# A change to a kernel

A Trainium2 kernel in raw Bass. Each change is traced through the code before it is run; then its result is given, and at the end why.

## The inputs

From the reference program:

~~~python
kernel_name = 'mk_macaron_d1_jaxref_r4_7463c1'
~~~

The reference program's inputs, by name, type and shape:

~~~text
L0_attn_x: float32 [4, 1024, 256]
L0_attn_Wq: float32 [256, 256]
L0_attn_bq: float32 [256]
L0_attn_Wk: float32 [256, 256]
L0_attn_bk: float32 [256]
L0_attn_Wv: float32 [256, 256]
L0_attn_bv: float32 [256]
L0_attn_Wo: float32 [256, 256]
L0_attn_bo: float32 [256]
L0_attn_J_attn: float32 [16, 16, 16]
L0_attn_lambda_attn: float32 []
L0_ffn_Wg: float32 [256, 8]
L0_ffn_W_in: float32 [8, 256, 1024]
L0_ffn_W_out: float32 [8, 512, 256]
~~~

## The kernel

This version passes the check below. Parts that the changes do not touch are left out, as marked.

~~~python
from contextlib import ExitStack
import concourse.bass as bass
from concourse import mybir
F32 = mybir.dt.float32
F32R = mybir.dt.float32r
BF16 = mybir.dt.bfloat16
I32 = mybir.dt.int32
ALU = mybir.AluOpType
ACT = mybir.ActivationFunctionType
AX = mybir.AxisListType
P = 128
BATCH, SEQ, D = 4, 1024, 256
TOK = BATCH * SEQ
NT = TOK // P
KD = D // P
EXP, TOPK, FF = 8, 2, 512
CAP = 1280
ST = CAP // P
KF = FF // P
ROW = D + 1
NOWHERE = 1 << 20
LN_EPS = 1e-5
CHUNKS = [(0, 512), (512, 512), (1024, 256)]
# ... lines 24 to 29 stand in the diff
            self.step_sems[name] = self.sem(name)
        return self.step_sems[name]
    def part(self, eng):
        eng.sem_inc(self.step_sem("parted"), 1)
    def sb(self, name, shape, dt=F32, ctx=None):
# ... lines 35 to 40 stand in the diff
        return [self.sem(f"{prefix}_{n}") for n in names.split()]
def chain(kit, eng, sem):
    def link(ins):
        kit.steps[sem] = kit.steps.get(sem, 0) + 1
        ins.then_inc(kit.step_sem(sem), 1)
        eng.wait_ge(kit.step_sem(sem), kit.steps[sem])
    return link
def constants(kit):
    nc = kit.nc
    c = {
        "ident": kit.sb("ident", [P, P]),
# ... lines 52 to 63 left out
HP = 32
PACK = 6 * HD
KT = SEQ // P
QC = 512
def build_constants(kit, c, x_dram):
    nc = kit.nc
    x_in, = kit.sems("const", "x_in")
    rank_i = kit.sb("rank_i", [P, EXP], I32)
    with nc.Block() as block:
        @block.sync
        def _(sp):
            xv = x_dram.rearrange("(t p) d -> p t d", p=P)
            for q in range(4):
                n = NT // 4
                sp.dma_start(c["x"][:, q * n * D:(q + 1) * n * D].rearrange("p (t d) -> p t d", d=D),
                             xv[:, q * n:(q + 1) * n, :]).then_inc(x_in, 16)
            sp.wait_ge(x_in, 64)
        @block.gpsimd
        def _(pool):
            link = chain(kit, pool, "pool_step")
            for name, v in (("ident", 0.0), ("ident_bf", 0.0), ("before_bf", 1.0), ("ones_bf", 1.0),
                            ("mask", 0.0)):
                link(nc.gpsimd.memset(c[name][:], v))
            for name in ("ident", "ident_bf"):
                link(nc.gpsimd.affine_select(out=c[name][:], in_=c[name][:], compare_op=ALU.not_equal, fill=1.0,
                                             base=0, pattern=[[-1, P]], channel_multiplier=1))
            link(nc.gpsimd.affine_select(out=c["before_bf"][:], in_=c["before_bf"][:], compare_op=ALU.is_ge, fill=0.0,
                                         base=-1, pattern=[[1, P]], channel_multiplier=-1))
            link(nc.gpsimd.affine_select(out=c["mask"][:, QC - P:], in_=c["mask"][:, QC - P:], compare_op=ALU.is_ge,
                                         fill=MASKED, base=0, pattern=[[-1, P]], channel_multiplier=1))
            link(nc.gpsimd.iota(rank_i[:], pattern=[[-1, EXP]], base=EXP, channel_multiplier=0))
            link(nc.gpsimd.tensor_copy(c["rank"][:], rank_i[:]))
def rstd_of(nc, link, mean, rstd, stats, tmp, root_ready, act_ready):
# ... lines 97 to 99 left out
    link(nc.vector.tensor_scalar(mean, mean, 0.5, None, ALU.mult))
    link(nc.vector.tensor_tensor(a, me, mo, ALU.subtract))
    link(nc.vector.tensor_tensor(a, a, a, ALU.mult))
    link(nc.vector.tensor_tensor(b, qe, qo, ALU.add))
    link(nc.vector.tensor_scalar(b, b, 1.0 / D, LN_EPS, ALU.mult, ALU.add))
    nc.vector.scalar_tensor_tensor(ve, a, 0.25, b, ALU.mult, ALU.add).then_inc(root_ready, 1)
    nc.vector.wait_ge(act_ready, 1)
    link(nc.vector.reciprocal(a, rstd))
    link(nc.vector.tensor_tensor(b, a, a, ALU.mult))
# ... lines 109 to 115 stand in the diff
        sb = lambda n, s, dt=F32: kit.sb(f"r{r}_{n}", s, dt, ctx)
        ps = lambda n, s: kit.ps(f"r{r}_{n}", s, ctx)
        wg = sb("wg", [P, KD, EXP])
        blank = sb("blank", [P, ST * ROW])
        stats = sb("stats", [P, NT, 6])
# ... lines 121 to 123 left out
        rows = sb("rows", [P, NT * ROW])
        rows3 = rows[:].rearrange("p (t c) -> p t c", c=ROW)
        xnT = [sb(f"xnT{u}", [P, KD, P]) for u in range(2)]
        logits = sb("logits", [P, NT * EXP])
# ... lines 128 to 132 left out
        cum = sb("cum", [P, TOPK * NT * EXP])
        ahead = sb("ahead", [P, TOPK * NT * EXP])
# ... lines 135 to 137 left out
        dest_i = sb("dest_i", [P, TOPK * NT], I32)
        id_i = sb("id_i", [P, NT], I32)
        den = sb("den", [P, NT])
        tp = [ps(f"tp{u}", [P, KD, P]) for u in range(2)]
        lg_ps = [ps(f"lg{u}", [P, 512]) for u in range(2)]
        within_ps = ps("within", [P, TOPK * NT * EXP])
# ... lines 144 to 157 stand in the diff
                    sp.dma_start(disp[e * CAP:(e + 1) * CAP, :].rearrange("(p j) c -> p (j c)", p=P),
                                 blank[:]).then_inc(filled, 16)
                    n += 1
                if r == 0:
                    zero = blank[:].rearrange("p (j c) -> p j c", c=ROW)[:, 0:8, 0:D]
                    for q in range(TOPK * NT // 8):
                        sp.dma_start(ydram[q * 8 * P:(q + 1) * 8 * P, :].rearrange("(p j) c -> p j c", p=P),
                                     zero).then_inc(filled, 16)
                        n += 1
                sp.wait_ge(filled, 16 * n)
            @block.gpsimd
            def _(pool):
                nc.gpsimd.memset(blank[:], 0.0).then_inc(blank_ready, 1)
                pool.wait_ge(blank_ready, 1)
                nc.gpsimd.memset(blank[:].rearrange("p (j c) -> p j c", c=ROW)[:, :, D].bitcast(I32),
                                 NOWHERE).then_inc(blank_ready, 1)
                nc.gpsimd.iota(id_i[:], pattern=[[P, NT]], base=0, channel_multiplier=1).then_inc(ids_ready, 1)
                pool.wait_ge(routed, 1)
                pool.wait_ge(row_kept, NT + U)
                pool.wait_ge(filled, 16 * (EXP + (8 if r == 0 else 0)))
                for k, sent in enumerate((sent0, sent1)):
                    if k:
                        pool.wait_ge(ids_moved, 1)
                    for t in range(NT):
                        nc.gpsimd.indirect_dma_start(
                            disp, bass.IndirectOffsetOnAxis(ap=dest_i[:, k * NT + t:k * NT + t + 1], axis=0),
                            rows3[:, t, :], None, bounds_check=EXP * CAP - 1, oob_is_err=False).then_inc(sent, 16)
                pool.wait_ge(sent1, 16 * NT)
            @block.vector
            def _(dve):
                link = chain(kit, dve, "dve_step")
                with nc.vector.Fori(0, NT // U) as i:
                    for u in range(U):
                        t = i * U + u
                        nc.vector.bn_stats(stats[:].rearrange("p t s -> p (t s)")[:, bass.ds(t * 6, 6)],
                                           x[:, bass.ds(t * D, D)]).then_inc(stats_done, 1)
                dve.wait_ge(stats_done, NT)
# ... lines 195 to 244 left out
                link(nc.vector.tensor_scalar(dest[:], rk[:], -float(CAP), float(EXP * CAP + NOWHERE), ALU.mult, ALU.add))
                link(nc.vector.tensor_tensor(dest[:], dest[:], slot[:], ALU.add))
                link(nc.vector.scalar_tensor_tensor(dest[:], keep[:], -float(NOWHERE), dest[:], ALU.mult, ALU.add))
                link(nc.vector.tensor_copy(dest_i[:], dest[:].rearrange("p k t -> p (k t)")))
                dve.wait_ge(ids_ready, 1)
                ids = rows3[:, :, D].bitcast(I32)
                nc.vector.tensor_copy(ids, id_i[:]).then_inc(routed, 1)
                link(nc.vector.tensor_tensor(best[:], best[:], keep[:], ALU.mult))
                link(nc.vector.tensor_tensor(den[:], best[:, 0, :], best[:, 1, :], ALU.add))
                link(nc.vector.tensor_scalar(den[:], den[:], 1e-9, None, ALU.max))
                link(nc.vector.reciprocal(den[:], den[:]))
# ... lines 256 to 261 stand in the diff
            def _(act):
                act.wait_ge(root_ready, 1)
                nc.scalar.activation(rstd[:], tmp[2][:], ACT.Sqrt).then_inc(root_done, 1)
                act.sem_inc(logits_done, 2)
                with nc.scalar.Fori(0, NT // U) as i:
                    for u in range(U):
                        t = i * U + u
                        act.wait_ge(tposed, t + 1 + U)
                        act.wait_ge(logits_done, t + 1)
                        nc.scalar.copy(xnT[u % 2][:], tp[u % 2][:]).then_inc(xnT_ready, 1)
# ... lines 272 to 277 stand in the diff
                pe.sem_inc(lg_free, 2)
                pe.sem_inc(xnT_ready, 2)
                def transposes(t, u):
                    pe.wait_ge(normed, t + 1)
                    pe.wait_ge(xnT_ready, t + 1)
                    for k in range(KD):
                        last = nc.tensor.transpose(tp[u % 2][:, k, :], stage[u][:, k * P:(k + 1) * P], c["ident"][:])
                    last.then_inc(tposed, 1)
                def project(t, u):
                    pe.wait_ge(xnT_ready, t + 3)
                    pe.wait_ge(lg_free, t + 1)
                    for k in range(KD):
                        last = nc.tensor.matmul(lg_ps[u % 2][:, 0:EXP], xnT[u % 2][:, k, :], wg[:, k, :],
                                                start=(k == 0), stop=(k == KD - 1))
                    last.then_inc(logits_done, 1)
                with nc.tensor.Fori(0, NT // U) as i:
                    for u in range(U):
                        transposes(i * U + u, u)
                        if u:
                            project(i * U + u - 1, u - 1)
                    project(i * U + U - 1, U - 1)
# ... lines 299 to 313 stand in the diff
        hid = [sb(f"hid{u}", [P, 512]) for u in range(2)]
        h_hi = [sb(f"h_hi{u}", [P, KF, 512], F32R) for u in range(2)]
        h_lo = [sb(f"h_lo{u}", [P, KF, 512], F32R) for u in range(2)]
        res = [sb(f"res{u}", [P, D]) for u in range(4)]
        tp = ps("tp", [P, KD, 512])
        a_ps = [ps(f"a{u}", [P, 512]) for u in range(2)]
# ... lines 320 to 358 stand in the diff
                link = chain(kit, pool, "pool_step")
                for q in range(RB):
# ... lines 361 to 529 stand in the diff
    with ExitStack() as ctx:
        y = [kit.sb(f"c{r}_y{u}", [P, TOPK, U, D], F32, ctx) for u in range(2)]
        mixed, first, stored = kit.sems(f"c{r}", "mixed first stored")
        y_in = kit.sems(f"c{r}_y_in", "0 1")
        with nc.Block() as block:
            @block.sync
            def _(sp):
                yv = ydram.rearrange("(k t p) d -> p k t d", k=TOPK, p=P)
                sp.sem_inc(mixed, 2 * U)
                with nc.sync.Fori(0, NT // U // 2) as i:
                    for u in range(2):
                        s = i * 2 + u
                        sp.wait_ge(mixed, (s + 1) * U)
                        for k in range(TOPK):
                            sp.dma_start(y[u][:, k, :, :], yv[:, k, bass.ds(s * U, U), :]).then_inc(y_in[u], 16)
            @block.vector
            def _(dve):
                with nc.vector.Fori(0, NT // U // 2) as i:
                    for u in range(2):
                        s = i * 2 + u
                        dve.wait_ge(y_in[u], (i + 1) * 16 * TOPK)
                        for k in range(TOPK):
                            if k:
                                dve.wait_ge(first, (s + 1) * U)
                            for v in range(U):
                                t = s * U + v
                                xt = x[:, bass.ds(t * D, D)]
                                nc.vector.scalar_tensor_tensor(
                                    xt, y[u][:, k, v, :], gates[:].rearrange("p k t -> p (k t)")[:, bass.ds(t + k * NT, 1)],
                                    xt, ALU.mult, ALU.add).then_inc(mixed if k else first, 1)
            if out_dram is not None:
                @block.scalar
                def _(act):
                    ov = out_dram.rearrange("(t p) d -> p t d", p=P)
                    with nc.scalar.Fori(0, NT // U) as i:
                        act.wait_ge(mixed, (i + 3) * U)
                        act.dma_start(ov[:, bass.ds(i * U, U), :],
                                      x[:].rearrange("p (t d) -> p t d", d=D)[:, bass.ds(i * U, U), :]).then_inc(stored, 16)
                    act.wait_ge(stored, NT // U * 16)
def project(kit, c, w, packs, v_dram):
    nc, x = kit.nc, c["x"]
    U = QC // P
    with ExitStack() as ctx:
        sb = lambda n, s, dt=F32: kit.sb(f"q_{n}", s, dt, ctx)
# ... lines 574 to 577 left out
        NW = 3 * KD * D
        w_raw = sb("w_raw", [P, NW + KD * P])
        w_hi, w_lo = (sb(n, [P, NW + KD * P], F32R) for n in ("w_hi", "w_lo"))
# ... lines 581 to 589 left out
        tp = ps("tp", [P, KD, QC])
# ... lines 591 to 601 left out
        with nc.Block() as block:
            @block.sync
            def _(sp):
# ... lines 605 to 636 left out
            def _(pool):
                nc.gpsimd.memset(w_raw[:, NW:], 0.0).then_inc(j_zero, 1)
                nc.gpsimd.memset(vals[:], 0.0).then_inc(v_ready, 1)
                pool.wait_ge(v_ready, 1)
                nc.gpsimd.memset(vals[:, :, :, HD:HD + 1], 1.0).then_inc(v_ready, 1)
                with nc.gpsimd.Fori(0, 2 * BATCH) as i:
                    for g in range(KD):
                        for n, (name, hi, lo) in enumerate((("q", Q_HI, Q_LO), ("k", K_HI, K_LO), ("tk", TK_HI, TK_LO))):
                            pool.wait_ge(hi_done, i * 10 + g * 5 + (1, 3, 4)[n])
                            nc.gpsimd.tensor_tensor(pack[g][:, lo, :], full[name][g][:], pack[g][:, hi, :].bitcast(F32),
                                                    ALU.subtract).then_inc(pool_lo, 1)
            @block.vector
            def _(dve):
# ... lines 650 to 695 left out
            def _(act):
# ... lines 697 to 731 left out
                            last = nc.tensor.transpose(tp[:, k, u * P:(u + 1) * P], stage[u][:, k * P:(k + 1) * P], c["ident"][:])
# ... lines 733 to 759 left out
def attend(kit, c, packs, v_dram, o_dram, bo_dram):
# ... lines 761 to 771 left out
    UNITS = [(qt, part) for qt in range(KT) for part in range(1 + (qt >= 4))]
    NU = len(UNITS)
    with ExitStack() as ctx:
        sb = lambda n, s, dt=F32: kit.sb(f"a_{n}", s, dt, ctx)
# ... lines 776 to 788 left out
        o_ps = ps("o", [P, QC])
# ... lines 790 to 808 left out
        with nc.Block() as block:
# ... lines 810 to 860 left out
                def body(i, u, last):
                    g = i * NB + u
                    for s in range(NS):
                        for z, (kt, col, q0, w, lead) in enumerate(on_diagonal(s)):
                            if z == 0:
                                pool.wait_ge(weighed, 2 + g * NS * GH + (s + 1) * GH)
                                kit.part(pool)
                            block_w = wts[(u * NS + s) % 2][:, :, col:col + P]
                            nc.gpsimd.affine_select(out=block_w, in_=block_w, compare_op=ALU.is_ge, fill=0.0, base=0,
                                                    pattern=[[0, GH], [1, P]], channel_multiplier=-1).then_inc(cleared, 1)
# ... lines 871 to 893 left out
                def body(i, u, last):
                    g = i * NB + u
                    for s in range(NS):
                        for j in range(GH):
                            q = s * GH + j
                            if not last:
                                maxima(g + 1, q // 6, (2 * (q % 6), 2 * (q % 6) + 1))
# ... lines 901 to 904 left out
            def _(act):
# ... lines 906 to 917 left out
                def body(i, u, last):
# ... lines 919 to 938 left out
            def _(pe):
# ... lines 940 to 943 left out
                def max_unit(n, ub, h, z):
                    qt, part = UNITS[z]
                    m = n * GH * NU + h * NU + z
                    pe.wait_ge(max_read, m + 1)
                    bank = m_ps[m_b(h, z)]
                    width = (qt + 1) * P - part * QC if part or qt < 4 else QC
                    stream = max(width, 2 * P)
                    last = nc.tensor.matmul(bank[:, 0:stream], qp[ub][0:PACK, h, qt * P:(qt + 1) * P],
# ... lines 952 to 956 left out
                    nc.tensor.transpose(t_ps[0:KT, 0:P], tops[h % 2][:], c["ident"][:]).then_inc(turned, 1)
                def score(g, u, s, j):
# ... lines 959 to 963 left out
                    for kt, col, q0, w, lead in blocks:
                        at = ch * QC + q0
                        last = nc.tensor.matmul(s_ps[q % 2][:, col - lead:col + w], kp[u][:, j, kt * P:(kt + 1) * P],
                                                qp[u][:, j, at - lead:at + w], start=True, stop=True)
                    last.then_inc(scored, 1)
                def mix(g, u, s, blocks, done):
                    ch = STEPS[s][0]
                    for kt, col, q0, w, lead in blocks:
# ... lines 972 to 975 left out
                        for j in range(GH):
                            pe.wait_ge(weighed, 2 + g * NS * GH + s * GH + j + 1)
                            last = nc.tensor.matmul(o_ps[j * HP:(j + 1) * HP, q0:q0 + w], vg[u][:, kt, j, :],
# ... lines 979 to 982 left out
                def body(i, u, last):
# ... lines 984 to 986 left out
                    for s in range(NS):
                        for j in range(GH):
# ... lines 989 to 993 left out
                            if s and j % 2:
                                blocks = STEPS[s - 1][1]
                                cut = (len(blocks) + 1) // 2
                                part = blocks[:cut] if j == 1 else blocks[cut:]
                                if len(blocks) == 1:
                                    part = blocks if j == 3 else []
# ... lines 1000 to 1012 left out
def project_out(kit, c, o_dram, inv_dram, wo_dram):
    nc, x = kit.nc, c["x"]
    U = QC // P
    with ExitStack() as ctx:
# ... lines 1017 to 1025 left out
        with nc.Block() as block:
            @block.sync
            def _(sp):
# ... lines 1029 to 1046 left out
            def _(dve):
# ... lines 1048 to 1068 left out
            def _(pe):
                pe.wait_ge(wo_in, 16)
                pe.sem_inc(y_read, 2)
                with nc.tensor.Fori(0, BATCH) as b:
                    for half in range(2):
                        i = b * 2 + half
                        pe.wait_ge(averaged, i + 1 + 2)
                        for u in range(U):
                            t = i * U + u
                            pe.wait_ge(y_read, t + 1)
                            for k in range(KD):
                                last = nc.tensor.matmul(y_ps[u % 2][:, 0:D], mean[half][:, k, u * P:(u + 1) * P], wo[:, k, :],
                                                        start=(k == 0), stop=(k == KD - 1))
                            last.then_inc(y_done, 1)
def program(nc, x, w, out):
    with ExitStack() as ctx:
        kit = Kit(nc, ctx)
        c = constants(kit)
        gates = kit.sb("gates", [P, TOPK, NT])
        scratch = lambda name, shape: nc.dram_tensor(name, shape, F32, kind="Internal").ap()
        disp = [scratch(f"disp{r}", (EXP * CAP, ROW)) for r in range(2)]
        ydram = scratch("choice_rows", (TOPK * TOK, D))
        spare = scratch("spare", (4, P, 16))
        packs = scratch("packs", (8, BATCH, D, SEQ))
        v_dram = scratch("values", (BATCH * NG, KT, P, GH * HP))
        o_dram = scratch("attended", (BATCH * NG, P, SEQ))
# ... lines 1095 to 1102 stand in the diff
        attend(kit, c, packs, v_dram, o_dram, w["bo"])
        project_out(kit, c, o_dram, inv_dram, w["WoT"])
        mixture(1, out)
_NAMES = ["Wg", "W_in", "W_out", "WqT", "WkT", "WvT", "WoT", "bq", "bk", "bv", "bo", "J", "lam"]
def kernel(**inputs):
    import numpy as np
# ... lines 1109 to 1111 left out
    arrays = {"x": a("L0_attn_x").reshape(TOK, D), "Wg": a("L0_ffn_Wg"), "W_in": a("L0_ffn_W_in"), "W_out": a("L0_ffn_W_out"),
# ... lines 1113 to 1123 left out
~~~

## The check

Each version is built for the chip and then run in the instruction-level simulator with its race detector on. The run must end, and the outputs must be finite and agree with the reference within bounds. A version can fail by a data race, a semaphore race, a deadlock, NaN or inf, wrong values, a read of memory that it has not written, or a refusal by the build. The simulator fills memory that was never written with NaN and refuses most reads of bytes that still belong to an earlier tile. The race detector takes semaphore waits and drains, with what follows from them, as order. Queue order serves between TensorE's matmuls and transposes, except in the row-tile case below; on another engine it does not order a compute instruction's write after an earlier compute instruction's read, whatever the distance. It also counts as data races, when nothing orders them, two engines on one PSUM bank and 32-partition quadrant, reads included; two matmuls from different row tiles of one tiling mode into one bank and quadrant; and two Pool instructions in which different Q7 cores both read or both write the same 16 partitions, the cores being counted from each operand's start partition. A wait on an engine's compute instruction covers its earlier compute instructions. Most reads of SBUF or PSUM bytes last written under another tensor's name are refused, padding included.

## Change 1, to the kernel above

~~~diff
--- before.py
+++ after.py
@@ -24,6 +24,7 @@
 class Kit:
     def __init__(self, nc, ctx):
         self.nc, self.ctx = nc, ctx
+        self.kept = {}
         self.steps, self.step_sems = {}, {}
     def step_sem(self, name):
         if name not in self.step_sems:
@@ -35,6 +36,16 @@
         return (ctx or self.ctx).enter_context(self.nc.sbuf_tensor(name, shape, dt))
     def ps(self, name, shape, ctx=None, dt=F32):
         return (ctx or self.ctx).enter_context(self.nc.psum_tensor(f"{name}_psum", shape, dt))
+    def sems_again(self, prefix, names):
+        if prefix not in self.kept:
+            self.kept[prefix] = self.sems(prefix, names)
+        else:
+            with self.nc.Block() as block:
+                @block.sync
+                def _(sp):
+                    for sem in self.kept[prefix]:
+                        sp.sem_clear(sem)
+        return self.kept[prefix]
     def sem(self, name):
         return self.ctx.enter_context(self.nc.semaphore(name))
     def sems(self, prefix, names):
@@ -109,7 +120,17 @@
     link(nc.vector.tensor_tensor(b, b, ve, ALU.mult))
     link(nc.vector.tensor_scalar(b, b, -0.5, 1.5, ALU.mult, ALU.add))
     link(nc.vector.tensor_tensor(rstd, a, b, ALU.mult))
-def route(kit, c, r, wg_dram, disp, ydram, gates):
+NIN, NOUT = KD * 2 * FF, KF * D
+W_PARTS = [(z * NIN // 2, (z + 1) * NIN // 2) for z in range(2)] + [(NIN, NIN + NOUT)]
+def expert_weights(kit, ctx, r):
+    sb = lambda n, dt=F32: kit.sb(f"e{r}_{n}", [P, NIN + NOUT], dt, ctx)
+    return {"raw": sb("w_raw"), "hi": [sb(f"w_hi{u}", F32R) for u in range(2)], "lo": [sb(f"w_lo{u}", F32R) for u in range(2)]}
+def load_weights(eng, weights, w_in_dram, w_out_dram, e, sem):
+    eng.dma_start(weights["raw"][:, 0:NIN].rearrange("p (k f) -> p k f", k=KD),
+                  w_in_dram.rearrange("e (k p) f -> p (e k) f", p=P)[:, bass.ds(e * KD, KD), :]).then_inc(sem, 16)
+    eng.dma_start(weights["raw"][:, NIN:].rearrange("p (k d) -> p k d", k=KF),
+                  w_out_dram.rearrange("e (k p) d -> p (e k) d", p=P)[:, bass.ds(e * KF, KF), :]).then_inc(sem, 16)
+def route(kit, c, r, wg_dram, w_in_dram, w_out_dram, disp, ydram, gates, weights):
     nc, x = kit.nc, c["x"]
     U = 4
     with ExitStack() as ctx:
@@ -144,14 +165,16 @@
         total_ps = ps("total", [P, TOPK * NT * EXP])
         (wg_in, blank_ready, filled, stats_done, root_ready, root_done, normed, row_kept,
          tposed, xnT_ready, logits_done, lg_free, centred, powered, hot_ready, counted,
-         ids_ready, routed, sent0, ids_moved, sent1) = kit.sems(
-            f"r{r}", "wg_in blank_ready filled stats_done root_ready root_done normed row_kept "
+         ids_ready, routed, ids_moved, w_loaded, w_split, w_rest) = kit.sems_again(
+            "route", "wg_in blank_ready filled stats_done root_ready root_done normed row_kept "
             "tposed xnT_ready logits_done lg_free centred powered hot_ready counted "
-            "ids_ready routed sent0 ids_moved sent1")
+            "ids_ready routed ids_moved w_loaded w_split w_rest")
+        sent0, sent1 = kit.sems(f"r{r}_sent", "0 1")
         with nc.Block() as block:
             @block.sync
             def _(sp):
                 sp.dma_start(wg[:], wg_dram.rearrange("(k p) e -> p k e", p=P)).then_inc(wg_in, 16)
+                load_weights(nc.sync, weights, w_in_dram, w_out_dram, 0, w_loaded)
                 sp.wait_ge(blank_ready, 2)
                 n = 0
                 for e in range(EXP):
@@ -256,6 +279,9 @@
                 link(nc.vector.tensor_scalar(den[:], den[:], 0.5, None, ALU.mult))
                 for k in range(TOPK):
                     link(nc.vector.tensor_tensor(gates[:, k, :], best[:, k, :], den[:], ALU.mult))
+                dve.wait_ge(w_split, 1)
+                nc.vector.tensor_tensor(weights["lo"][0][:], weights["raw"][:], weights["hi"][0][:].bitcast(F32),
+                                        ALU.subtract).then_inc(w_rest, 1)
                 dve.wait_ge(sent0, 16 * NT)
                 nc.vector.tensor_scalar(ids, ids, TOK, None, ALU.add).then_inc(ids_moved, 1)
             @block.scalar
@@ -272,6 +298,8 @@
                         nc.scalar.copy(rows[:, bass.ds(t * ROW, D)], stage[u][:]).then_inc(row_kept, 1)
                 act.wait_ge(centred, 1)
                 nc.scalar.activation(prob[:], prob[:], ACT.Exp).then_inc(powered, 1)
+                act.wait_ge(w_loaded, 32)
+                nc.scalar.copy(weights["hi"][0][:], weights["raw"][:]).then_inc(w_split, 1)
             @block.tensor
             def _(pe):
                 pe.wait_ge(wg_in, 16)
@@ -299,15 +327,12 @@
                 pe.wait_ge(hot_ready, 1)
                 nc.tensor.matmul(within_ps[:], c["before_bf"][:], hot_bf[:], start=True, stop=True)
                 nc.tensor.matmul(total_ps[:], c["ones_bf"][:], hot_bf[:], start=True, stop=True).then_inc(counted, 1)
-def experts(kit, c, r, w_in_dram, w_out_dram, disp, ydram, spare):
+def experts(kit, c, r, w_in_dram, w_out_dram, disp, ydram, spare, weights):
     nc = kit.nc
     with ExitStack() as ctx:
         sb = lambda n, s, dt=F32: kit.sb(f"e{r}_{n}", s, dt, ctx)
         ps = lambda n, s: kit.ps(f"e{r}_{n}", s, ctx)
-        NIN, NOUT = KD * 2 * FF, KF * D
-        w_raw = sb("w_raw", [P, NIN + NOUT])
-        w_hi = [sb(f"w_hi{u}", [P, NIN + NOUT], F32R) for u in range(2)]
-        w_lo = [sb(f"w_lo{u}", [P, NIN + NOUT], F32R) for u in range(2)]
+        w_raw, w_hi, w_lo = weights["raw"], weights["hi"], weights["lo"]
         slots = [sb(f"slots{u}", [P, ST * ROW]) for u in range(2)]
         s_hi, s_lo = sb("s_hi", [P, KD, CAP], F32R), sb("s_lo", [P, KD, CAP], F32R)
         act_a = [sb(f"act_a{u}", [P, 512]) for u in range(2)]
@@ -320,39 +345,45 @@
         g_ps = [ps(f"g{u}", [P, 512]) for u in range(2)]
         o_ps = [ps(f"o{u}", [P, 512]) for u in range(2)]
         (w_loaded, w_split, w_rest, s_tposed, s_hi_done, s_lo_done, a_done, g_done, gelu_done, hid_done,
-         h_hi_done, h_lo_done, o_done, res_ready, slots_free) = kit.sems(
-            f"e{r}", "w_loaded w_split w_rest s_tposed s_hi_done s_lo_done a_done g_done gelu_done hid_done "
+         h_hi_done, h_lo_done, o_done, res_ready, slots_free) = kit.sems_again(
+            "experts", "w_loaded w_split w_rest s_tposed s_hi_done s_lo_done a_done g_done gelu_done hid_done "
             "h_hi_done h_lo_done o_done res_ready slots_free")
-        slots_in = kit.sems(f"e{r}_slots_in", "0 1")
+        slots_in = kit.sems_again("experts_slots_in", "0 1")
         y_sent = kit.sems(f"e{r}_y_sent", "0 1 2 3")
-        NC = len(CHUNKS)
+        NC, NW = len(CHUNKS), len(W_PARTS)
         w_in_at = lambda w, k, f: w[:, k * 2 * FF + f * P:k * 2 * FF + (f + 1) * P]
         w_out_at = lambda w, k: w[:, NIN + k * D:NIN + (k + 1) * D]
-        SPLIT0, HID0, O0, RES0, Y0 = 1, 2, 2 * ST, 2, 16
+        HID0, O0, RES0, Y0 = 2, 2 * ST, 2, 16
         RB = len(res)
         sent_in = lambda q, n: len([m for m in range(n) if m % RB == q])
         BODY = 2 * ST
         SENT = sent_in(0, BODY) * 16
         assert all(sent_in(q, BODY) * 16 == SENT for q in range(RB))
         m_ = lambda u, ci, f: (u * NC + ci) * KF + f
+        def in_turn(eng, body):
+            with eng.Fori(0, EXP // 2 - 1) as i:
+                body(i, 0, True)
+                body(i, 1, True)
+            body(EXP // 2 - 1, 0, True)
+            body(EXP // 2 - 1, 1, False)
         with nc.Block() as block:
             @block.sync
             def _(sp):
-                sp.sem_inc(w_rest, SPLIT0)
-                sp.sem_inc(slots_free, 2)
-                w_in_v = w_in_dram.rearrange("e (k p) f -> p (e k) f", p=P)
-                w_out_v = w_out_dram.rearrange("e (k p) d -> p (e k) d", p=P)
+                sp.sem_inc(w_rest, NW)
                 disp_v = disp.rearrange("(q j) c -> q (j c)", j=ST)
-                with nc.sync.Fori(0, EXP // 2) as i:
-                    for u in range(2):
-                        e = i * 2 + u
-                        sp.wait_ge(slots_free, e + 1)
-                        sp.dma_start(slots[u][:], disp_v[bass.ds(e * P, P), :]).then_inc(slots_in[u], 16)
-                        sp.wait_ge(w_rest, e + 1)
-                        sp.dma_start(w_raw[:, 0:NIN].rearrange("p (k f) -> p k f", k=KD),
-                                     w_in_v[:, bass.ds(e * KD, KD), :]).then_inc(w_loaded, 16)
-                        sp.dma_start(w_raw[:, NIN:].rearrange("p (k d) -> p k d", k=KF),
-                                     w_out_v[:, bass.ds(e * KF, KF), :]).then_inc(w_loaded, 16)
+                def load_slots(e, u):
+                    sp.dma_start(slots[u][:], disp_v[bass.ds(e * P, P), :]).then_inc(slots_in[u], 16)
+                def load_next(e, u, first=False):
+                    if not first:
+                        sp.wait_ge(slots_free, e)
+                    load_slots(e, u)
+                    sp.wait_ge(w_rest, e * NW)
+                    load_weights(nc.sync, weights, w_in_dram, w_out_dram, e, w_loaded)
+                load_slots(0, 0)
+                load_next(1, 1, first=True)
+                with nc.sync.Fori(0, EXP // 2 - 1) as i:
+                    load_next(i * 2 + 2, 0)
+                    load_next(i * 2 + 3, 1)
             @block.gpsimd
             def _(pool):
                 last_row = nc.gpsimd.to_reg(TOPK * TOK - 1)
@@ -361,169 +392,197 @@
                     link(nc.gpsimd.memset(res[q][:], 0.0))
                 for q in range(RB):
                     nc.gpsimd.dma_start(spare[q], res[q][:, 0:16]).then_inc(y_sent[q], Y0)
-                with nc.gpsimd.Fori(0, EXP // 2) as i:
-                    for u in range(2):
-                        e = i * 2 + u
-                        def rests(ci):
-                            n = CHUNKS[ci][1]
-                            for f in range(KF):
-                                m = e * NC * KF + ci * KF + f
-                                pool.wait_ge(h_hi_done, m + 1)
-                                hh = h_hi[(u * NC + ci) % 2][:, f, 0:n]
-                                nc.gpsimd.tensor_tensor(h_lo[(u * NC + ci) % 2][:, f, 0:n], hid[m_(u, ci, f) % 2][:, 0:n],
-                                                        hh.bitcast(F32), ALU.subtract).then_inc(h_lo_done, 1)
-                        def send(ci):
-                            c0, n = CHUNKS[ci]
-                            for j in range(c0 // P, (c0 + n) // P):
-                                pool.wait_ge(res_ready, e * ST + j + 1 + RES0)
-                                kit.part(pool)
-                                at = bass.IndirectOffsetOnAxis(
-                                    ap=slots[u][:, j * ROW + D:j * ROW + D + 1].bitcast(I32), axis=0)
-                                nc.gpsimd.indirect_dma_start(ydram, at, res[(u * ST + j) % RB][:], None,
-                                                             bounds_check=last_row,
-                                                             oob_is_err=False).then_inc(y_sent[(u * ST + j) % RB], 16)
-                        pool.wait_ge(w_split, e + 1)
-                        nc.gpsimd.tensor_tensor(w_lo[u][:], w_raw[:], w_hi[u][:].bitcast(F32),
-                                                ALU.subtract).then_inc(w_rest, 1)
-                        rests(0)
-                        rests(1)
-                        send(0)
-                        rests(2)
-                        send(1)
-                        send(2)
-                        for q in range(RB):
-                            pool.wait_ge(y_sent[q], Y0 + i * SENT + sent_in(q, (u + 1) * ST) * 16)
-                        pool.sem_inc(slots_free, 1)
+                def body(i, u, more):
+                    e = i * 2 + u
+                    def rests(ci):
+                        n = CHUNKS[ci][1]
+                        for f in range(KF):
+                            m = e * NC * KF + ci * KF + f
+                            pool.wait_ge(h_hi_done, m + 1)
+                            hh = h_hi[(u * NC + ci) % 2][:, f, 0:n]
+                            nc.gpsimd.tensor_tensor(h_lo[(u * NC + ci) % 2][:, f, 0:n], hid[m_(u, ci, f) % 2][:, 0:n],
+                                                    hh.bitcast(F32), ALU.subtract).then_inc(h_lo_done, 1)
+                    def send(ci):
+                        c0, n = CHUNKS[ci]
+                        for j in range(c0 // P, (c0 + n) // P):
+                            pool.wait_ge(res_ready, e * ST + j + 1 + RES0)
+                            kit.part(pool)
+                            at = bass.IndirectOffsetOnAxis(
+                                ap=slots[u][:, j * ROW + D:j * ROW + D + 1].bitcast(I32), axis=0)
+                            nc.gpsimd.indirect_dma_start(ydram, at, res[(u * ST + j) % RB][:], None,
+                                                         bounds_check=last_row,
+                                                         oob_is_err=False).then_inc(y_sent[(u * ST + j) % RB], 16)
+                    rests(0)
+                    for q in range(RB):
+                        pool.wait_ge(y_sent[q], Y0 + i * SENT + sent_in(q, u * ST) * 16)
+                    pool.sem_inc(slots_free, 1)
+                    rests(1)
+                    send(0)
+                    rests(2)
+                    send(1)
+                    send(2)
+                in_turn(nc.gpsimd, body)
+                for q in range(RB):
+                    pool.wait_ge(y_sent[q], Y0 + EXP // 2 * SENT)
             @block.vector
             def _(dve):
                 dve.sem_inc(o_done, O0)
-                with nc.vector.Fori(0, EXP // 2) as i:
-                    for u in range(2):
-                        e = i * 2 + u
-                        def slots_lo(ci):
-                            c0, n = CHUNKS[ci]
-                            dve.wait_ge(s_hi_done, e * NC + ci + 1)
-                            nc.vector.tensor_tensor(s_lo[:, :, c0:c0 + n], tp[:, :, 0:n],
-                                                    s_hi[:, :, c0:c0 + n].bitcast(F32),
-                                                    ALU.subtract).then_inc(s_lo_done, 1)
-                        def hidden(ci):
-                            n = CHUNKS[ci][1]
-                            h = (u * NC + ci) % 2
-                            c0 = CHUNKS[ci - 2][0] + CHUNKS[ci - 2][1] - (0 if ci >= 2 else CAP)
-                            dve.wait_ge(o_done, e * ST + c0 // P + O0)
-                            for f in range(KF):
-                                m = e * NC * KF + ci * KF + f
-                                q = m_(u, ci, f) % 2
-                                dve.wait_ge(gelu_done, m + 1)
-                                dve.wait_ge(g_done, m + 1)
-                                dve.wait_ge(h_lo_done, m + 1)
-                                nc.vector.tensor_tensor(hid[q][:, 0:n], act_a[q][:, 0:n], g_ps[q][:, 0:n],
-                                                        ALU.mult).then_inc(hid_done, 1)
-                                dve.wait_ge(hid_done, m + 1 + HID0)
-                                nc.vector.tensor_copy(h_hi[h][:, f, 0:n], hid[q][:, 0:n]).then_inc(h_hi_done, 1)
-                        dve.wait_ge(w_loaded, (e + 1) * 32)
-                        dve.wait_ge(o_done, (e - 1) * ST + O0)
-                        nc.vector.tensor_copy(w_hi[u][:], w_raw[:]).then_inc(w_split, 1)
-                        slots_lo(0)
-                        slots_lo(1)
-                        hidden(0)
-                        slots_lo(2)
-                        hidden(1)
-                        hidden(2)
+                def slots_lo(e, ci):
+                    c0, n = CHUNKS[ci]
+                    dve.wait_ge(s_hi_done, e * NC + ci + 1)
+                    nc.vector.tensor_tensor(s_lo[:, :, c0:c0 + n], tp[:, :, 0:n],
+                                            s_hi[:, :, c0:c0 + n].bitcast(F32), ALU.subtract).then_inc(s_lo_done, 1)
+                def body(i, u, more):
+                    e = i * 2 + u
+                    def hidden(ci):
+                        n = CHUNKS[ci][1]
+                        h = (u * NC + ci) % 2
+                        c0 = CHUNKS[ci - 2][0] + CHUNKS[ci - 2][1] - (0 if ci >= 2 else CAP)
+                        dve.wait_ge(o_done, e * ST + c0 // P + O0)
+                        for f in range(KF):
+                            m = e * NC * KF + ci * KF + f
+                            q = m_(u, ci, f) % 2
+                            dve.wait_ge(gelu_done, m + 1)
+                            dve.wait_ge(g_done, m + 1)
+                            dve.wait_ge(h_lo_done, m + 1)
+                            nc.vector.tensor_tensor(hid[q][:, 0:n], act_a[q][:, 0:n], g_ps[q][:, 0:n],
+                                                    ALU.mult).then_inc(hid_done, 1)
+                            dve.wait_ge(hid_done, m + 1 + HID0)
+                            nc.vector.tensor_copy(h_hi[h][:, f, 0:n], hid[q][:, 0:n]).then_inc(h_hi_done, 1)
+                    def weights_rest(z):
+                        a, b = W_PARTS[z]
+                        dve.wait_ge(w_split, e * NW + z + 1)
+                        nc.vector.tensor_tensor(w_lo[1 - u][:, a:b], w_raw[:, a:b], w_hi[1 - u][:, a:b].bitcast(F32),
+                                                ALU.subtract).then_inc(w_rest, 1)
+                    hidden(0)
+                    slots_lo(e, 2)
+                    if more:
+                        weights_rest(0)
+                    hidden(1)
+                    if more:
+                        weights_rest(1)
+                        weights_rest(2)
+                    hidden(2)
+                    if more:
+                        slots_lo(e + 1, 0)
+                        slots_lo(e + 1, 1)
+                slots_lo(0, 0)
+                slots_lo(0, 1)
+                in_turn(nc.vector, body)
             @block.scalar
             def _(act):
                 act.sem_inc(hid_done, HID0)
                 act.sem_inc(h_lo_done, HID0)
-                with nc.scalar.Fori(0, EXP // 2) as i:
-                    for u in range(2):
-                        e = i * 2 + u
-                        def slots_hi(ci):
-                            c0, n = CHUNKS[ci]
-                            act.wait_ge(s_tposed, e * NC + ci + 1)
-                            nc.scalar.copy(s_hi[:, :, c0:c0 + n], tp[:, :, 0:n]).then_inc(s_hi_done, 1)
-                        def gelu(ci):
-                            n = CHUNKS[ci][1]
-                            for f in range(KF):
-                                m = e * NC * KF + ci * KF + f
-                                q = m_(u, ci, f) % 2
-                                act.wait_ge(a_done, m + 1)
-                                act.wait_ge(hid_done, m + 1)
-                                nc.scalar.activation(act_a[q][:, 0:n], a_ps[q][:, 0:n], ACT.Gelu).then_inc(gelu_done, 1)
-                        def results(ci):
-                            c0, n = CHUNKS[ci]
-                            for j in range(c0 // P, (c0 + n) // P):
-                                m = e * ST + j
-                                act.wait_ge(o_done, m + 1 + O0)
-                                b = u * ST + j
-                                act.wait_ge(y_sent[b % RB], Y0 + SENT * i + b // RB * 16)
-                                nc.scalar.copy(res[b % RB][:], o_ps[(u * ST + j) % 2][:, 0:D]).then_inc(res_ready, 1)
-                        slots_hi(0)
-                        slots_hi(1)
-                        gelu(0)
-                        slots_hi(2)
-                        gelu(1)
-                        results(0)
-                        gelu(2)
-                        results(1)
-                        results(2)
+                def slots_hi(e, ci):
+                    c0, n = CHUNKS[ci]
+                    act.wait_ge(s_tposed, e * NC + ci + 1)
+                    nc.scalar.copy(s_hi[:, :, c0:c0 + n], tp[:, :, 0:n]).then_inc(s_hi_done, 1)
+                def body(i, u, more):
+                    e = i * 2 + u
+                    def gelu(ci):
+                        n = CHUNKS[ci][1]
+                        for f in range(KF):
+                            m = e * NC * KF + ci * KF + f
+                            q = m_(u, ci, f) % 2
+                            act.wait_ge(a_done, m + 1)
+                            act.wait_ge(hid_done, m + 1)
+                            nc.scalar.activation(act_a[q][:, 0:n], a_ps[q][:, 0:n], ACT.Gelu).then_inc(gelu_done, 1)
+                    def results(ci):
+                        c0, n = CHUNKS[ci]
+                        for j in range(c0 // P, (c0 + n) // P):
+                            m = e * ST + j
+                            act.wait_ge(o_done, m + 1 + O0)
+                            b = u * ST + j
+                            act.wait_ge(y_sent[b % RB], Y0 + SENT * i + b // RB * 16)
+                            nc.scalar.copy(res[b % RB][:], o_ps[(u * ST + j) % 2][:, 0:D]).then_inc(res_ready, 1)
+                    def weights_high(z):
+                        a, b = W_PARTS[z]
+                        if z == 0:
+                            act.wait_ge(w_loaded, (e + 1) * 32)
+                            act.wait_ge(o_done, e * ST + O0)
+                        nc.scalar.copy(w_hi[1 - u][:, a:b], w_raw[:, a:b]).then_inc(w_split, 1)
+                    gelu(0)
+                    slots_hi(e, 2)
+                    if more:
+                        weights_high(0)
+                    gelu(1)
+                    if more:
+                        weights_high(1)
+                    results(0)
+                    if more:
+                        weights_high(2)
+                    gelu(2)
+                    if more:
+                        slots_hi(e + 1, 0)
+                    results(1)
+                    if more:
+                        slots_hi(e + 1, 1)
+                    results(2)
+                slots_hi(0, 0)
+                slots_hi(0, 1)
+                in_turn(nc.scalar, body)
             @block.tensor
             def _(pe):
                 pe.sem_inc(s_lo_done, 1)
                 pe.sem_inc(res_ready, RES0)
-                with nc.tensor.Fori(0, EXP // 2) as i:
-                    for u in range(2):
-                        e = i * 2 + u
-                        def transposes(ci):
-                            c0, n = CHUNKS[ci]
-                            if ci == 0:
-                                pe.wait_ge(slots_in[u], (i + 1) * 16)
-                            pe.wait_ge(s_lo_done, e * NC + ci + 1)
-                            for j in range(n // P):
-                                for k in range(KD):
-                                    at = (c0 // P + j) * ROW + k * P
-                                    last = nc.tensor.transpose(tp[:, k, j * P:(j + 1) * P], slots[u][:, at:at + P],
-                                                               c["ident"][:])
-                            last.then_inc(s_tposed, 1)
-                        def up(ci):
-                            c0, n = CHUNKS[ci]
-                            pe.wait_ge(s_lo_done, e * NC + ci + 2)
-                            if ci == 0:
-                                pe.wait_ge(w_rest, e + 1 + SPLIT0)
-                            for f in range(KF):
-                                m = e * NC * KF + ci * KF + f
-                                q = m_(u, ci, f) % 2
-                                pe.wait_ge(hid_done, m + 1)
-                                for half, bank, done in ((0, a_ps, a_done), (KF, g_ps, g_done)):
-                                    terms = [(w, s, k) for k in range(KD)
-                                             for w, s in ((w_hi[u], s_hi), (w_hi[u], s_lo), (w_lo[u], s_hi))]
-                                    for z, (w, s, k) in enumerate(terms):
-                                        last = nc.tensor.matmul(bank[q][:, 0:n], w_in_at(w, k, half + f),
-                                                                s[:, k, c0:c0 + n], start=(z == 0),
-                                                                stop=(z == len(terms) - 1))
-                                    last.then_inc(done, 1)
-                        def down(ci):
-                            c0, n = CHUNKS[ci]
-                            h = (u * NC + ci) % 2
-                            pe.wait_ge(h_lo_done, e * NC * KF + (ci + 1) * KF + HID0)
-                            for j in range(n // P):
-                                m = e * ST + c0 // P + j
-                                pe.wait_ge(res_ready, m + 1)
-                                terms = [(w, s, k) for k in range(KF)
-                                         for w, s in ((w_hi[u], h_hi[h]), (w_lo[u], h_hi[h]), (w_hi[u], h_lo[h]))]
+                def transposes(e, u, tile, ci):
+                    c0, n = CHUNKS[ci]
+                    if ci == 0:
+                        pe.wait_ge(slots_in[u], (tile + 1) * 16)
+                    pe.wait_ge(s_lo_done, e * NC + ci + 1)
+                    for j in range(n // P):
+                        for k in range(KD):
+                            at = (c0 // P + j) * ROW + k * P
+                            last = nc.tensor.transpose(tp[:, k, j * P:(j + 1) * P], slots[u][:, at:at + P], c["ident"][:])
+                    last.then_inc(s_tposed, 1)
+                def body(i, u, more):
+                    e = i * 2 + u
+                    def up(ci):
+                        c0, n = CHUNKS[ci]
+                        pe.wait_ge(s_lo_done, e * NC + ci + 2)
+                        if ci == 0:
+                            pe.wait_ge(w_rest, (e + 1) * NW)
+                        for f in range(KF):
+                            m = e * NC * KF + ci * KF + f
+                            q = m_(u, ci, f) % 2
+                            pe.wait_ge(hid_done, m + 1)
+                            for half, bank, done in ((0, a_ps, a_done), (KF, g_ps, g_done)):
+                                terms = [(w, s, k) for k in range(KD)
+                                         for w, s in ((w_hi[u], s_hi), (w_hi[u], s_lo), (w_lo[u], s_hi))]
                                 for z, (w, s, k) in enumerate(terms):
-                                    last = nc.tensor.matmul(o_ps[(u * ST + c0 // P + j) % 2][:, 0:D],
-                                                            s[:, k, j * P:(j + 1) * P], w_out_at(w, k),
-                                                            start=(z == 0), stop=(z == len(terms) - 1))
-                                last.then_inc(o_done, 1)
-                        transposes(0)
-                        transposes(1)
-                        up(0)
-                        transposes(2)
-                        up(1)
-                        down(0)
-                        up(2)
-                        down(1)
-                        down(2)
+                                    last = nc.tensor.matmul(bank[q][:, 0:n], w_in_at(w, k, half + f),
+                                                            s[:, k, c0:c0 + n], start=(z == 0),
+                                                            stop=(z == len(terms) - 1))
+                                last.then_inc(done, 1)
+                    def down(ci):
+                        c0, n = CHUNKS[ci]
+                        h = (u * NC + ci) % 2
+                        pe.wait_ge(h_lo_done, e * NC * KF + (ci + 1) * KF + HID0)
+                        for j in range(n // P):
+                            m = e * ST + c0 // P + j
+                            pe.wait_ge(res_ready, m + 1)
+                            terms = [(w, s, k) for k in range(KF)
+                                     for w, s in ((w_hi[u], h_hi[h]), (w_lo[u], h_hi[h]), (w_hi[u], h_lo[h]))]
+                            for z, (w, s, k) in enumerate(terms):
+                                last = nc.tensor.matmul(o_ps[(u * ST + c0 // P + j) % 2][:, 0:D],
+                                                        s[:, k, j * P:(j + 1) * P], w_out_at(w, k),
+                                                        start=(z == 0), stop=(z == len(terms) - 1))
+                            last.then_inc(o_done, 1)
+                    next_tile = i + u
+                    up(0)
+                    transposes(e, u, i, 2)
+                    up(1)
+                    down(0)
+                    up(2)
+                    if more:
+                        transposes(e + 1, 1 - u, next_tile, 0)
+                    down(1)
+                    if more:
+                        transposes(e + 1, 1 - u, next_tile, 1)
+                    down(2)
+                transposes(0, 0, 0, 0)
+                transposes(0, 0, 0, 1)
+                in_turn(nc.tensor, body)
 def combine(kit, c, r, ydram, gates, out_dram):
     nc, x = kit.nc, c["x"]
     U = 4
@@ -1095,8 +1154,10 @@
         inv_dram = scratch("inverse_sums", (P, QC))
         build_constants(kit, c, x)
         def mixture(r, to):
-            route(kit, c, r, w["Wg"], disp[r], ydram, gates)
-            experts(kit, c, r, w["W_in"], w["W_out"], disp[r], ydram, spare)
+            with ExitStack() as both:
+                weights = expert_weights(kit, both, r)
+                route(kit, c, r, w["Wg"], w["W_in"], w["W_out"], disp[r], ydram, gates, weights)
+                experts(kit, c, r, w["W_in"], w["W_out"], disp[r], ydram, spare, weights)
             combine(kit, c, r, ydram, gates, to)
         mixture(0, None)
         project(kit, c, w, packs, v_dram)
~~~

### Trace

1. Hunks in order.
 - `Kit`: adds `kept` and `sems_again`, which creates semaphores at the first call for a prefix and clears them from SP in a Block of their own at the next.
 - `expert_weights`, `load_weights`: `w_raw`, `w_hi`, `w_lo` now outlive `route`.
 - `route`: shares semaphores, keeps `sent0`/`sent1` fresh, loads expert 0's weights, splits them on ACT and DVE.
 - `experts` head: same weight tensors, shared semaphores, `NW = 3`, `SPLIT0` gone, `in_turn` with three loop trips and two trailing bodies.
 - SP: slot and weight loads run ahead.
 - Pool: weight subtraction gone, `slots_free` moved after `rests(0)`.
 - DVE, ACT, PE: weight split in thirds, next expert's transposes and slot split moved into the current body.
 - `mixture`: an outer `both` stack.

2. Semaphore reuse. Can an old increment or wait meet the clear? Second-mixture clears come after the first mixture and the attention Blocks. DMA counters are consumed: `wg_in` by PE, `w_loaded` by ACT at 32, `slots_in` by PE, `filled` by SP and Pool. Scatter counters `sent` and `y_sent` are new each round and not cleared. The clear sits in its own Block, before the one that uses the semaphores. The order between Blocks is the builder's; its lines are not printed, and the Block sequence already separates tensors reused in the same memory. Route's `w_loaded` and experts' are different prefixes, so counts do not mix.

3. Space. Weights: NIN = 2048, NOUT = 1024, 3072*4 = 12288 bytes, five tensors, 61440. Does `route` still fit beside them? The large known items are `x` 32768, `rows` 32896, `blank` 10280, with small ones after. `experts` holds the same weights and `x`, plus slots 20560, s_hi/s_lo 20480, h_hi/h_lo 32768, and smaller buffers, which is larger than `rows` plus `blank`. Far from the limit on the printed sizes. PSUM allocations do not change.

4. Route's weight work. SP issues two DMAs, 16 each; `act.wait_ge(w_loaded, 32)` needs both. ACT writes `hi[0]` as F32R, then `w_split` 1. DVE waits for 1 and writes `lo[0]`; `raw` is covered through ACT's wait. Operands start at partition 0, all in SBUF, legal for both engines. Could DVE stall the `sent0` wait and Pool? ACT's copy depends only on `powered` work and the load, which SP issues before waiting on `blank_ready`. No cycle.

5. Experts' weight counters. SP adds 3 to `w_rest`. PE at e=0 waits `(0+1)*3 = 3`: `hi[0]`, `lo[0]` come from the earlier Block. SP loads e=1 after waiting for 3. ACT at e=0 waits `w_loaded` 32 and `o_done` 0+20, which DVE supplies; it writes `w_hi[1]` in parts 0:1024, 1024:2048, 2048:3072, w_split 1, 2, 3. DVE waits 1, 2, 3 and raises `w_rest` to 6. PE e=1 waits 6; SP's load of e=2 waits 6, so raw is no longer read by either engine. At e=3: ACT waits 128 and 50, writes `w_hi[0]`, last read by e=2, whose tenth result makes o_done 50. At e=6: loads reach 7*32 = 224, w_rest 24; PE e=7 waits 24. e=7 has `more` False and no load is left. Could DVE increment `w_rest` before SP's initial 3? Its first one follows a load that SP issues after the `sem_inc`.

6. Slots. Load 0 and load 1 go first into different buffers. Load 2 waits `slots_free` 2, raised in body 1 after waiting `sent_in(q, 10)` = 3,3,2,2 sends, so 64,64,48,48 with Y0: all of expert 0's scatters, which read slots[0] for indices. Are PE's transposes of slots[0] finished? Body 1's `rests(0)` waits on `h_hi_done` from up(0) of e=1, behind them on PE. Load 7 waits 7, raised in body 6 after expert 5. The last wait is 16 + 4*80 = 336 per semaphore, twenty sends of 16 plus Y0. `next_tile = i + u`: from e=0, slots[1] needs 16; from e=1, slots[0] needs 32; from e=6, slots[1] needs 64. All match the load counts.

7. Slot split overwriting. `slots_hi(e+1, 0)` writes s_hi columns 0:512 that up(0) of e reads. ACT waits `s_tposed` of a transpose issued after up(2) of e on PE, and a wait on an engine's compute instruction covers its earlier compute instructions. Chunk 2 of e+1 comes after up(0) of e+1. DVE writes s_lo only after `s_hi_done`. `tp`: transposes wait `s_lo_done` e*3+ci+1 with one seeded, so the previous DVE read, and the ACT read before it, are over. That also keeps PE, ACT and DVE apart in the `tp` banks, which the Trainium skill's PSUM page requires.

8. Deadlock in a body. ACT: gelu0, slots_hi(e,2), wh0, gelu1, wh1, results0, wh2, gelu2, slots_hi(e+1,0), results1, slots_hi(e+1,1), results2. wh0 waits for load e+1; for e≥1 that needs slots_free e+1, from Pool's rests(0) of e, fed by gelu(0), already issued, and by scatters of e-1, already issued. DVE's wr0 precedes hidden(1) and needs wh0, which precedes gelu1. wr2 needs results(0), which needs down(0) and rests(0): satisfied before hidden(2). hidden(2) needs gelu(2) and Pool's rests; `send(0)` between them needs results(0), done.

9. Second half. PE's transposes(e+1,0) need slots_lo(e,2), done, and slots loaded in step 6. down(1) needs res_ready 7 at its third tile, m=6 at e=0; results(0) plus the seed give 6, and results(1) starts after slots_hi(e+1,0), whose transpose PE has already issued. results(1) at b=4 needs send(0), issued after rests(1). transposes(e+1,1) need slots_lo(e+1,0), after hidden(2), which needs o_done for down(0) only. results(2) needs send(1), after rests(2). No cycle is closed.

10. Other reuse. h_hi at e=1 ci=0: CHUNKS[-2] gives 1024-1280 = -256, so o_done 10-2+20 = 28, eight results of e=0, which ends buffer 1's last user. Removing DVE's old `w_hi` copy dropped a wait on `o_done` for (e-1), now carried by ACT's wait and passed on by `w_split`. Pool writing `w_lo` is gone; DVE alone writes it. Pool's `rests(2)` after `send(0)` were already neighbours; `rests(0)` of the next expert now directly follows `send(2)` too, and all of them begin at partition 0.

11. Weighing. No fault stands. The riskiest new access is the early overwrite of `w_hi[1-u]` during expert e, closed by `act.wait_ge(o_done, e * ST + O0)`; the next is the slot reload, closed by Pool's `y_sent` wait before `slots_free`. The residual doubt is the semaphore clearing, which rests on unprinted Block ordering. The forecast is a pass.

Verdict before the run: it passes the check (chance of passing: 84 in 100).

### Result

The version passed the check.

## Why change 1 passed

A near version failed with a semaphore race:

~~~text
SemaphoreRace: Pool (I-9220) drains, which waits for semaphore $120 route_sent0 to reach 1024, the software DGE's count for the DMAs it queued on it, but the semaphore is at 512 after being decremented or cleared without a dma_reset: on hardware Pool is still waiting (dma_reset the semaphore before clearing it).
~~~

From that version to this one:

~~~diff
--- before.py
+++ after.py
@@ -166,8 +166,9 @@
         (wg_in, blank_ready, filled, stats_done, root_ready, root_done, normed, row_kept,
          tposed, xnT_ready, logits_done, lg_free, centred, powered, hot_ready, counted,
-         ids_ready, routed, sent0, ids_moved, sent1, w_loaded, w_split, w_rest) = kit.sems_again(
+         ids_ready, routed, ids_moved, w_loaded, w_split, w_rest) = kit.sems_again(
             "route", "wg_in blank_ready filled stats_done root_ready root_done normed row_kept "
             "tposed xnT_ready logits_done lg_free centred powered hot_ready counted "
-            "ids_ready routed sent0 ids_moved sent1 w_loaded w_split w_rest")
+            "ids_ready routed ids_moved w_loaded w_split w_rest")
+        sent0, sent1 = kit.sems(f"r{r}_sent", "0 1")
         with nc.Block() as block:
             @block.sync
@@ -349,5 +350,5 @@
             "h_hi_done h_lo_done o_done res_ready slots_free")
         slots_in = kit.sems_again("experts_slots_in", "0 1")
-        y_sent = kit.sems_again("experts_y_sent", "0 1 2 3")
+        y_sent = kit.sems(f"e{r}_y_sent", "0 1 2 3")
         NC, NW = len(CHUNKS), len(W_PARTS)
         w_in_at = lambda w, k, f: w[:, k * 2 * FF + f * P:k * 2 * FF + (f + 1) * P]
~~~

The riskiest place is the recycling of semaphores: `sems_again` clears a set with `sp.sem_clear(sem)` before its second use. The rule comes from the message. The software DGE keeps its own count for the DMAs that Pool queued on a semaphore, and a clear without a `dma_reset` does not lower that count.

`route` queues NT = 32 scatters on `sent0`, each adding 16, so one round gives 512. In the near version `sent0` was in the recycled list. In the second round the cleared semaphore reached 512 again, while the DGE's count stood at 1024, and Pool's drain would wait for ever on hardware.

The line that prevents this is `sent0, sent1 = kit.sems(f"r{r}_sent", "0 1")`: each round gets new semaphores. `y_sent = kit.sems(f"e{r}_y_sent", "0 1 2 3")` does the same for the expert scatters, also queued by Pool. The near version recycled these too; that they would raise the same message is likely, but not run in isolation.

The DMA semaphores that are still recycled, `wg_in`, `filled`, `w_loaded` and `slots_in`, count DMAs issued from SP, which the Trainium skill's DMA page assigns to the hardware DGE. The message speaks only of the software DGE's count.

The trace in hindsight. The forecast was right. Step 2 came nearest: it noted that the "Scatter counters" are "new each round and not cleared", but not that the software DGE's count makes this necessary. Steps 5 to 10 settle the weight, slot and ordering risks. 

Step 2 rested on unprinted Block ordering, and step 3 on route buffers in left-out lines. The pass settles, for the simulator, step 11's doubt about clearing and step 3's about space.

To carry over. When a change recycles semaphores by clearing them, check which engine queued the DMAs counted on each one: those that Pool queues need fresh semaphores or a `dma_reset` before the clear.
